# A change to a kernel

A Trainium2 kernel in Tile. Each change is traced through the code before it is run; then its result is given, and at the end why.

## The inputs

The reference program's inputs, by name, type and shape:

~~~text
L0_attn_x: float32 [16, 256, 256]
L0_attn_wq_codes: float32 [256, 2048]
L0_attn_wq_scales: float32 [8, 2048]
L0_attn_bq: float32 [2048]
L0_attn_wk_codes: float32 [256, 2048]
L0_attn_wk_scales: float32 [8, 2048]
L0_attn_bk: float32 [2048]
L0_attn_wv_codes: float32 [256, 2048]
L0_attn_wv_scales: float32 [8, 2048]
L0_attn_bv: float32 [2048]
L0_attn_wo_codes: float32 [2048, 256]
L0_attn_wo_scales: float32 [64, 256]
L0_attn_bo: float32 [256]
L0_ffn_gate_weight: float32 [64, 256]
L0_ffn_Wg: float32 [64, 176, 256]
L0_ffn_Wu: float32 [64, 176, 256]
L0_ffn_Wd: float32 [64, 256, 176]
L0_ffn_Sg: float32 [352, 256]
L0_ffn_Su: float32 [352, 256]
L0_ffn_Sd: float32 [256, 352]
~~~

## The kernel

This version passes the check below. Parts that the changes do not touch are left out, as marked.

~~~python
import math
from contextlib import ExitStack
import concourse.bass as bass
import concourse.tile as tile
from concourse import mybir
from concourse._compat import with_exitstack
from concourse.masks import make_identity, make_upper_triangular
F32 = mybir.dt.float32
F32R = mybir.dt.float32r
I32 = mybir.dt.int32
U32 = mybir.dt.uint32
AF = mybir.ActivationFunctionType
ALU = mybir.AluOpType
AX = mybir.AxisListType
PSUM = bass.MemoryType.PSUM
P = 128
B, S, D = 16, 256, 256
NH, HD = 16, 128
FEAT = NH * HD
T = B * S
NC = T // P
DC = D // P
# ... lines 23 to 25 left out
E, M, CAP, K = 64, 176, 96, 6
NG, TG, GS = 8, 3, 8
MH = M // 2
MS = 352
EPS = 1e-5
SC = 1.0 / math.sqrt(HD)
FLOOR = -87.3
EG = 4
CG = 4
MS_CH = [(0, 128), (128, 128), (256, 96)]
RW = D + 16
# ... lines 37 to 44 stand in the diff
    nc = tc.nc
    x_v = x.rearrange("(c p) d -> p c d", p=P)
    out_v = out.rearrange("(c p) d -> p c d", p=P)
    dram = ctx.enter_context(tc.tile_pool(name="dram", bufs=1, space=bass.MemoryType.DRAM))
    h_d = dram.tile([T, D], F32, name="h_d")
    hT_d = dram.tile([P, NC // CG, DC, CG * P], F32, name="hT_d")
    ovT_d = dram.tile([E, T], F32, name="ovT_d")
    buf_d = dram.tile([E * CAP, RW], F32, name="buf_d")
    y_ds = [dram.tile([T + CAP, D], F32, name=f"y{i}_d") for i in range(NY)]
    keep = ctx.enter_context(tc.tile_pool(name="keep", bufs=1))
    xs = keep.tile([P, NC, D], F32, name="xs")
    lastt = keep.tile([P, E], F32, name="lastt")
    ident = keep.tile([P, P], F32, name="ident")
    eps_t = keep.tile([P, 1], F32, name="eps_t")
    nc.vector.memset(eps_t, EPS)
    make_identity(nc, ident)
    def layer_stats(pool, src, n, tag, out):
        st = pool.tile([P, n, 6], F32, tag=f"{tag}st", name=f"{tag}st")
        mv = pool.tile([P, n, 2], F32, tag=f"{tag}mv", name=f"{tag}mv")
        for c in range(n):
            nc.vector.bn_stats(st[:, c, :], src[:, c, :])
            nc.vector.bn_aggr(mv[:, c, :], st[:, c, :])
            if c == 1 and n > 2:
                yield
        sd = pool.tile([P, n], F32, tag=f"{tag}sd", name=f"{tag}sd")
        rs = pool.tile([P, n], F32, tag=f"{tag}rs", name=f"{tag}rs")
        nc.scalar.activation(sd, mv[:, :, 1], AF.Sqrt, bias=eps_t)
        nc.vector.reciprocal(rs, sd)
        out[:] = mv, rs
        yield
    def attention(split):
        wt = F32R if split else F32
        nm_ = "a" if split else "b"
        ph1, ph0 = ExitStack(), ExitStack()
        rc = ph0.enter_context(tc.tile_pool(name="rc" + nm_, bufs=1, side="right"))
        psm = ph0.enter_context(tc.tile_pool(name="psm" + nm_, bufs=2, side="right", space=PSUM, reuse_waits="tile"))
        rt = None
        wp = ph1.enter_context(tc.tile_pool(name="wp" + nm_, bufs=1))
        cp = ph1.enter_context(tc.tile_pool(name="cp" + nm_, bufs=1))
        at = ph1.enter_context(tc.tile_pool(name="at" + nm_, bufs=2))
        ps = ph1.enter_context(tc.tile_pool(name="ps" + nm_, bufs=2, space=PSUM))
# ... lines 86 to 90 left out
        nc.vector.tensor_scalar(ones, tri0, 0.0, 1.0, ALU.mult, ALU.add)
# ... lines 92 to 94 left out
        nc.gpsimd.iota(base, [[CAP, E]], base=1, channel_multiplier=0, allow_small_or_imprecise_dtypes=True)
        tokid = rc.tile([P, NC], F32, name="tokid")
        nc.gpsimd.iota(tokid, [[P, NC]], base=0, channel_multiplier=1, allow_small_or_imprecise_dtypes=True)
        toki = rc.tile([P, NC], I32, name="toki")
        nc.gpsimd.iota(toki, [[P, NC]], base=0, channel_multiplier=1)
# ... lines 100 to 105 left out
        wk2 = stage.enter_context(tc.tile_pool(name="wk2" + nm_, bufs=2, side="right"))
# ... lines 107 to 110 left out
        from0 = wk2.tile([NR, HPG * P], F32, tag="scale", name="from0", bufs=4)
        nc.vector.tensor_scalar(from0, under, 0.0, None, ALU.is_ge)
        nc.vector.scalar_tensor_tensor(
            sel.rearrange("r k p -> r (k p)"), under, float(QB), from0, ALU.is_lt, ALU.mult
        )
        zero = cp.tile([P, 256], F32, name="zero")
        empty = cp.tile([CAP, RW], F32, name="empty")
        nc.gpsimd.memset(empty[:, D:RW], 0.0)
        nc.gpsimd.iota(empty[:, D : D + 1].bitcast(I32), [[0, 1]], base=T, channel_multiplier=1)
        nc.gpsimd.memset(empty[:, ME : ME + K], -1.0)
        FW = HPG * HD
        views = {
# ... lines 123 to 125 left out
            "wo": (wo.rearrange("(h p) d -> p h d", p=P), so),
        }
        ws, fetched = {}, {}
# ... lines 129 to 133 left out
        def fetch(nm, j):
            codes, scales = piece_of(nm, j)
            a, f = codes.shape[1] // 2, codes.shape[2]
            s = wk2.tile([NR, FW], F32, tag="scale", name=f"s{nm}{j}", bufs=4)[0 : scales.shape[0], 0:f]
            nc.sync.dma_start(s, scales)
            cs = []
            for i in range(2):
                c = wk2.tile([P, a, f], F32, tag="codes", name=f"c{nm}{j}_{i}", bufs=7)
                nc.sync.dma_start(c, codes[:, i * a : (i + 1) * a, :])
                cs.append(c.rearrange("p a f -> p (a f)"))
            fetched[nm, j] = cs, s
        def make_piece(nm, j, on_path):
            n, f = (HPG, D) if nm == "wo" else (DC, FW)
            ws[nm, j] = wp.tile([P, n, f], wt, tag=f"{nm}{j}", name=f"{nm}{j}")
            w = ws[nm, j].rearrange("p a f -> p (a f)")
            cs, s = fetched.pop((nm, j))
            r = s.shape[0]
            if split:
                sr = wk2.tile([NR, FW], F32R, tag="sr", name=f"sr{nm}{j}", bufs=1)[0:r, 0:f]
                nc.scalar.copy(sr, s)
                s = sr
            for i in range(2):
                half = slice(i * FW, (i + 1) * FW)
# ... lines 157 to 217 left out
        def in_stats(c0, n, finish=True):
            for c in range(c0, c0 + n):
                st = at.tile([P, 6], F32, tag="inst", name=f"inst{c}")
# ... lines 221 to 228 left out
        def norm_in(b):
            xn = at.tile([P, 2, D], F32, tag="xn", name=f"xn{b}")
            for c in range(2):
                n = 2 * b + c
                nc.vector.tensor_scalar(
                    xn[:, c, :], xs[:, n, :], in_mv[:, n, 0:1], in_rs[:, n : n + 1], ALU.subtract, ALU.mult
# ... lines 235 to 240 left out
            nc.scalar.copy(xnT[b][0], pt)
            if split:
                nc.vector.tensor_tensor(xnT[b][1], pt, xnT[b][0].bitcast(F32), ALU.subtract)
        vs = {}
        def project_v(b, j, c):
            if c == 0:
                vs[b, j] = at.tile([P, 2, FW], F32, tag="v", name=f"v{b}_{j}", bufs=2)
            pv = psm.tile([P, FW], F32, tag="misc", name=f"pv{b}_{j}_{c}")
            terms = [(x, dc) for dc in range(DC) for x in xnT[b]]
            for i, (x, dc) in enumerate(terms):
                nc.tensor.matmul(
                    pv, lhsT=x[:, dc, c * P : (c + 1) * P], rhs=ws["wv", j][:, dc, :],
                    start=i == 0, stop=i == len(terms) - 1,
                )
            nc.scalar.copy(vs[b, j][:, c, :], pv)
        qks, pexp, pT, oT = {}, {}, {}, {}
        marks = []
        def project_qk(b, h):
            j, o = h // HPG, (h % HPG) * HD
            pq = ps.tile([P, 2, S], F32, tag="qk", name=f"pq{b}_{h}")
            for m, w in enumerate((ws["wq", j], ws["wk", j])):
                terms = [(x, dc) for dc in range(DC) for x in xnT[b]]
                for i, (x, dc) in enumerate(terms):
# ... lines 264 to 267 left out
            qk = at.tile([P, 2, S], F32, tag="qk", name=f"qk{b}_{h}", bufs=3)
            marks[0:] = [nc.vector.tensor_tensor(qk, pq, bqk_t[:, h, :].unsqueeze(2).to_broadcast([P, 2, S]), ALU.add)]
            qks[b, h] = qk
        def scores(b, h):
            qk = qks.pop((b, h))
            sc = ps.tile([P, 2, S], F32, tag="sc", name=f"sc{b}_{h}")
            for c in range(2):
                nc.tensor.matmul(sc[:, c, :], lhsT=qk[:, 0, c * P : (c + 1) * P], rhs=qk[:, 1, :], start=True, stop=True)
            nm = at.tile([P, 2], F32, tag="nm", name=f"nm{b}_{h}")
            nc.vector.tensor_reduce(nm, sc, AX.X, ALU.max, negate=True)
            nms = at.tile([P, 2], F32, tag="nms", name=f"nms{b}_{h}")
            nc.vector.tensor_scalar_mul(nms, nm, SC)
            pe = at.tile([P, 2, S], F32, tag="pe", name=f"pe{b}_{h}", bufs=3)
            ssum = at.tile([P, 2], F32, tag="ssum", name=f"ssum{b}_{h}")
            for c in range(2):
                nc.scalar.activation(
                    pe[:, c, :], sc[:, c, :], AF.Exp, bias=nms[:, c : c + 1], scale=SC, accum_out=ssum[:, c : c + 1]
                )
            rs = at.tile([P, 2], F32, tag="rsum", name=f"rsum{b}_{h}")
            nc.vector.reciprocal(rs, ssum)
            for c in range(2):
                nc.vector.tensor_scalar_mul(pe[:, c, :], pe[:, c, :], rs[:, c : c + 1])
            pexp[b, h] = pe
        def turn(b, h):
            pe = pexp.pop((b, h))
            pt = ps.tile([P, 2, S], F32, tag="pt", name=f"pt{b}_{h}", bufs=1)
# ... lines 294 to 296 left out
            pT[b, h] = at.tile([P, 2, S], F32, tag="pT", name=f"pT{b}_{h}")
            nc.scalar.copy(pT[b, h], pt)
        def weigh(b, h):
            if h == 0:
                oT[b] = parts_of(at, [P, NH, S], "oT", f"oT{b}", 1)
            t = pT.pop((b, h))
            v, o = vs[b, h // HPG], (h % HPG) * HD
            po = ps.tile([P, S], F32, tag="o", name=f"po{b}_{h}", bufs=1)
            for kc in range(2):
                nc.tensor.matmul(po, lhsT=v[:, kc, o : o + HD], rhs=t[:, kc, :], start=kc == 0, stop=kc == 1)
            nc.vector.tensor_scalar_add(oT[b][0][:, h, :], po, bv_t[:, h : h + 1])
            if split:
                nc.vector.scalar_tensor_tensor(
                    oT[b][1][:, h, :], po, bv_t[:, h : h + 1], oT[b][0][:, h, :].bitcast(F32), ALU.add, ALU.subtract
                )
        att = {}
        def project_out(b):
            g = b // 2
            if b % 2 == 0:
                att[g] = rt.tile([P, CG, D], F32, tag="att", name=f"att{g}", bufs=1)
            o = oT.pop(b)
            for c in range(2):
                pp = psm.tile([P, D], F32, tag="misc", name=f"pp{b}_{c}")
                terms = [(x, h) for h in range(NH) for x in o]
                for i, (x, h) in enumerate(terms):
                    nc.tensor.matmul(
                        pp, lhsT=x[:, h, c * P : (c + 1) * P], rhs=ws["wo", h // HPG][:, h % HPG, :],
                        start=i == 0, stop=i == len(terms) - 1,
                    )
                nc.vector.tensor_tensor(att[g][:, (b % 2) * 2 + c, :], pp, bo_t, ALU.add)
        def last_tokens():
# ... lines 328 to 330 left out
            nc.vector.tensor_reduce(lf, pl, AX.X, ALU.max)
            li = rt.tile([E, 1], I32, name="li")
            nc.vector.tensor_copy(li, lf)
            hl = rt.tile([E, D], F32, name="hl")
            nc.gpsimd.indirect_dma_start(
                out=hl, out_offset=None, in_=h_d[:, :],
                in_offset=bass.IndirectOffsetOnAxis(ap=li[:, 0:1], axis=0),
                bounds_check=T - 1, oob_is_err=False,
            )
            hls.append(hl)
        hls = []
        def put_last():
            ins = nc.gpsimd.dma_start(buf_d.rearrange("(e c) d -> e c d", c=CAP)[:, CAP - 1, 0:D], hls[0])
            tc.declare_no_dep(ins.ins, group="scatter" + nm_, reason="the scatters fill no last slot")
            tc.add_to_no_dep_group("scatter" + nm_, ins.ins)
# ... lines 346 to 351 stand in the diff
                    yield range(c, c + 2)
            def tile_of(*shape, dt=F32, tag, bufs=1):
                t = rt.tile([P, CG * shape[0], *shape[1:]], dt, tag=tag, name=f"{tag}{c0}", bufs=bufs)
                return t[:, 0 : n * shape[0]]
# ... lines 356 to 362 stand in the diff
                for c in cs:
                    nc.vector.tensor_scalar(
                        a[:, c, :], a[:, c, :], mv[:, c, 0:1], rs[:, c : c + 1], ALU.subtract, ALU.mult
                    )
                if fine:
                    yield
            x1 = xs[:, c0 : c0 + n, :]
            nc.vector.tensor_add(x1, x1, a)
            yield
# ... lines 372 to 378 stand in the diff
                for c in cs:
                    nc.vector.tensor_scalar(
                        h[:, c, 0:D], x1[:, c, :], mv[:, c, 0:1], rs[:, c : c + 1], ALU.subtract, ALU.mult
                    )
                if fine and cs[0] == 0:
                    yield
            nc.gpsimd.dma_start(h_d.rearrange("(c p) d -> p c d", p=P)[:, c0 : c0 + n, :], h[:, :, 0:D])
            nc.vector.tensor_copy(h[:, :, D].bitcast(I32), toki[:, c0 : c0 + n])
            nc.vector.memset(h[:, :, MW + K : RW], 0.0)
            yield
            hT = rt.tile([P, DC, CG * P], F32, tag="hT", name=f"hT{c0}")[:, :, 0 : n * P]
            for dc in range(DC):
                pt = psm.tile([P, n * P], F32, tag="misc", name=f"hp{c0}_{dc}")
                for c in range(n):
                    nc.tensor.transpose(pt[:, c * P : (c + 1) * P], h[:, c, dc * P : (dc + 1) * P], ident)
                nc.scalar.copy(hT[:, dc, :], pt)
            nc.scalar.dma_start(hT_d[:, g, :, c1 * P : (c1 + n) * P], hT)
            yield
            pl = psm.tile([P, n, E], F32, tag="misc", name=f"pl{c0}")
            for c in range(n):
                for dc in range(DC):
                    nc.tensor.matmul(
                        pl[:, c, :], lhsT=hT[:, dc, c * P : (c + 1) * P], rhs=gate_t[:, dc, :],
                        start=dc == 0, stop=dc == DC - 1,
                    )
            mx = tile_of(1, tag="mx")
            nc.vector.tensor_reduce(mx, pl, AX.X, ALU.max)
            z = tile_of(1, E, tag="z")
# ... lines 407 to 418 stand in the diff
            gv = tile_of(1, 8, tag="gv")
            gi = tile_of(1, 8, dt=U32, tag="gi")
            for cs in halves():
                for c in cs:
                    nc.vector.max(gv[:, c, :], gm[:, c, :])
                    nc.vector.max_index(gi[:, c, :], gv[:, c, :], gm[:, c, :])
                if fine:
                    yield
            gf = tile_of(1, TG, tag="gf")
            nc.vector.tensor_copy(gf, gi[:, :, 0:TG])
            go = tile_of(1, TG, NG, tag="go")
            nc.vector.tensor_tensor(
                go, iota[:, 0:NG].unsqueeze(1).unsqueeze(1).to_broadcast([P, n, TG, NG]),
                gf.unsqueeze(3).to_broadcast([P, n, TG, NG]), ALU.is_equal,
            )
            gk = tile_of(1, NG, tag="gk")
            nc.vector.tensor_reduce(gk, go.rearrange("p c k g -> p c g k"), AX.X, ALU.add)
            gb = tile_of(1, NG, tag="gb")
            nc.vector.tensor_scalar(gb, gk, -FLOOR, FLOOR, ALU.mult, ALU.add)
            if fine:
                yield
            key = tile_of(1, E, tag="key")
            key4 = key.rearrange("p c (g s) -> p (c g) s", s=GS)
            nc.vector.scalar_tensor_tensor(
                key4, z.rearrange("p c (g s) -> p (c g) s", s=GS), FLOOR,
                gk.rearrange("p c g -> p (c g)").unsqueeze(2).to_broadcast([P, n * NG, GS]), ALU.max, ALU.mult,
            )
            nc.vector.tensor_tensor(
                key4, key4, gb.rearrange("p c g -> p (c g)").unsqueeze(2).to_broadcast([P, n * NG, GS]), ALU.add
            )
            yield
            kv = tile_of(1, 8, tag="kv")
            ki = tile_of(1, 8, dt=U32, tag="ki")
            for cs in halves():
                for c in cs:
                    nc.vector.max(kv[:, c, :], key[:, c, :])
# ... lines 455 to 466 stand in the diff
            nc.vector.tensor_tensor(
                oh, iota.unsqueeze(1).to_broadcast([P, n * 2, E]), k2.unsqueeze(2).to_broadcast([P, n * 2, E]), ALU.is_equal
            )
            oh4 = oh.rearrange("p (c k) e -> p c k e", k=2)
            if fine:
                yield
            for c in range(n):
                nc.vector.match_replace(key[:, c, :], kv[:, c, :], key[:, c, :], 1.0)
            if fine:
                yield
            mk = tile_of(1, E, dt=F32R, tag="mk")
# ... lines 478 to 484 stand in the diff
                nc.vector.tensor_add(runs[:, c + 1, :], runs[:, c, :].bitcast(F32), mkf[:, c, :])
                nc.vector.scalar_tensor_tensor(
                    lastt, mkf[:, c, :], tokid[:, c0 + c : c0 + c + 1], lastt, ALU.mult, ALU.max
                )
                if fine and c == 1:
                    yield
            nc.vector.tensor_copy(run, runs[:, n, :].bitcast(F32))
            pp = psm.tile([P, n, E], F32, tag="misc", name=f"pos{c0}")
            nc.tensor.matmul(pp, lhsT=ones, rhs=runs[:, 0:n, :], start=True, stop=False)
            nc.tensor.matmul(pp, lhsT=tri, rhs=mk, start=False, stop=True)
            pos = tile_of(1, E, tag="key")
# ... lines 496 to 501 stand in the diff
            num = tile_of(1, E, tag="z")
            nc.vector.tensor_tensor(num, pos, base.unsqueeze(1).to_broadcast([P, n, E]), ALU.add)
            nc.vector.tensor_tensor(num, num, low, ALU.mult)
            if fine:
                yield
            sv = tile_of(1, 8, tag="sv")
            for c in range(n):
                nc.vector.max(sv[:, c, :], num[:, c, :])
            ov = tile_of(1, 8, tag="ov")
            nc.vector.tensor_scalar(ov, sv, 0.0, far, ALU.is_equal, ALU.mult)
            si = tile_of(1, 8, dt=I32, tag="si", bufs=2)
            nc.vector.scalar_tensor_tensor(si, ov, -1.0, sv, ALU.add, ALU.add)
            for c in range(n):
                for k in range(K):
                    ins = nc.gpsimd.indirect_dma_start(
                        out=buf_d[:, :],
                        out_offset=bass.IndirectOffsetOnAxis(ap=si[:, c, k : k + 1], axis=0),
                        in_=h[:, c, :], in_offset=None,
                        bounds_check=E * CAP - 1, oob_is_err=False,
                    )
                    tc.declare_no_dep(ins.ins, group="scatter" + nm_, reason="no two write one row within the bound")
                    tc.add_to_no_dep_group("scatter" + nm_, ins.ins)
            if final:
                put_last()
            yield
            wov = tile_of(1, E, tag="z")
            nc.vector.tensor_tensor(wov, mkf, low, ALU.subtract)
            nc.vector.tensor_tensor(ez, ez, zr.unsqueeze(2).to_broadcast([P, n, E]), ALU.mult)
            nc.vector.tensor_tensor(wov, wov, ez, ALU.mult)
            pt = psm.tile([E, n * P], F32, tag="misc", name=f"wovp{c0}")
            for c in range(n):
                nc.tensor.transpose(pt[:, c * P : (c + 1) * P], wov[:, c, :], ident)
            yield
            ovT = rt.tile([P, DC, CG * P], F32, tag="hT", name=f"ovT{c0}")[0:E, 0, 0 : n * P]
            nc.scalar.copy(ovT, pt)
            nc.scalar.dma_start(ovT_d[:, c0 * P : (c0 + n) * P], ovT)
        def check_codes(n):
            todo = [(nm, j, i) for nm in views for j in range(NPC) for i in range(2)]
            if chks:
                nc.vector.tensor_tensor(bits, bits, chks.pop(), ALU.bitwise_or)
            if n < len(todo):
                nm, j, i = todo[n]
                codes = piece_of(nm, j)[0]
                a = codes.shape[1] // 2
                t = rt.tile([P, a, codes.shape[2]], F32, tag="chk", name=f"chk{nm}{j}_{i}")
                nc.sync.dma_start(t, codes[:, i * a : (i + 1) * a, :])
                chks.append(t.rearrange("p a f -> p (a f)").bitcast(I32))
        chks = []
        def find_bits():
# ... lines 551 to 553 left out
            nc.vector.tensor_reduce(f2[:, 0:1], bits, AX.X, ALU.max)
            nc.vector.tensor_reduce(f2[:, 1:2], sc_bits.rearrange("p a b -> p (a b)"), AX.X, ALU.max)
            f1 = cp.tile([P, 1], F32, name="f1")
            nc.vector.tensor_reduce(f1, f2, AX.X, ALU.max)
# ... lines 558 to 560 left out
            nc.vector.tensor_reduce(ff, pf, AX.X, ALU.max)
# ... lines 562 to 574 left out
        for i in range(n + 4):
            if i < n:
                b, h = steps[i]
                if later and later[0][0] == i:
                    make_piece(*later.pop(0)[1:], False)
                    if not later:
                        stage.close()
                        rt = ph0.enter_context(
                            tc.tile_pool(name="rt" + nm_, bufs=1, side="right", reuse_waits="tile")
                        )
                if 2 <= i < 8 or 18 <= i < 10 + NC:
                    with tc.issue_after(marks[0].ins):
                        in_stats(i if i < 8 else i - 10, 1, i in (7, 9 + NC))
# ... lines 588 to 598 left out
                project_v(bb, hh // HPG, (i % HPG) // 2)
            if 2 <= i <= n + 1:
                turn(*steps[i - 2])
            if i >= 4 and i % NH == 3:
                bb = i // NH - 1
                project_out(bb)
                if bb == B - 2:
                    routing.append(route(2 * bb, 2))
                elif bb % 2 == 1 and bb < B - 1:
                    routing.append(route(2 * bb - 2, CG))
            if 3 <= i <= n + 2:
# ... lines 610 to 618 stand in the diff
            for _ in r:
                pass
        ph1.close()
        return flag, route(NC - 2, 2), ph0
    def ffn(nm_, last_route, ph0):
        EN = mybir.EngineType
        ph2, ph3, ph4 = ExitStack(), ExitStack(), ExitStack()
        cp = ph2.enter_context(tc.tile_pool(name="cp2" + nm_, bufs=1, reuse_waits="tile"))
        ep = ph2.enter_context(tc.tile_pool(name="ep" + nm_, bufs=2, reuse_waits="tile"))
        ewp = ph3.enter_context(tc.tile_pool(name="ewp" + nm_, bufs=EWB, reuse_waits="tile"))
        ps = ph2.enter_context(tc.tile_pool(name="ps2" + nm_, bufs=2, space=PSUM, reuse_waits="tile"))
        eids = cp.tile([CAP, E], F32, name="eids")
        nc.gpsimd.iota(eids, [[1, E]], base=0, channel_multiplier=0, allow_small_or_imprecise_dtypes=True)
        last = cp.tile([CAP, 1], F32, name="last")
        nc.gpsimd.iota(last, [[0, 1]], base=0, channel_multiplier=1, allow_small_or_imprecise_dtypes=True)
        nc.vector.tensor_scalar(last, last, float(CAP - 1), None, ALU.is_equal)
        ol = cp.tile([E, D], F32, name="ol")
        sg_t = cp.tile([P, DC, MS], F32, name="sg_t")
        nc.sync.dma_start(sg_t, sgT.rearrange("(c p) m -> p c m", p=P))
        su_t = cp.tile([P, DC, MS], F32, name="su_t")
        nc.sync.dma_start(su_t, suT.rearrange("(c p) m -> p c m", p=P))
        sd_t = cp.tile([P, len(MS_CH), D], F32, name="sd_t")
        for i, (m0, m) in enumerate(MS_CH):
            nc.sync.dma_start(sd_t[0:m, i, :], sdT[m0 : m0 + m, :])
        hTs, aTs, gus = {}, {}, {}
# ... lines 644 to 659 stand in the diff
                aTs[g] = ep.tile([P, len(MS_CH), CG * P], F32, tag="aT", name=f"aT{g}")
            pg, pu = gus.pop((g, i))
            sg = ep.tile([P, CG * P], F32, tag="ssg", name=f"ssg{g}_{i}")
            nc.scalar.activation(sg[0:m, :], pg[0:m, :], AF.Silu)
            nc.vector.tensor_mul(aTs[g][0:m, i, :], sg[0:m, :], pu[0:m, :])
        def shared_out(po, g, c, start, stop):
            for i, (m0, m) in enumerate(MS_CH):
                nc.tensor.matmul(
# ... lines 668 to 681 stand in the diff
            w_g = ewp.tile([P, EG, DC, M], F32, tag="wg", name=f"wg{g}")
            nc.sync.dma_start(w_g, wg[:, g * EG : (g + 1) * EG])
            w_u = ewp.tile([P, EG, DC, M], F32, tag="wu", name=f"wu{g}")
            nc.sync.dma_start(w_u, wu[:, g * EG : (g + 1) * EG])
            w_d = ewp.tile([MH, EG, 2, D], F32, tag="wd", name=f"wd{g}")
# ... lines 687 to 712 stand in the diff
                pass
        ph0.close()
        xp = ph4.enter_context(tc.tile_pool(name="xp" + nm_, bufs=2, side="right", reuse_waits="tile"))
# ... lines 716 to 722 stand in the diff
            nc.vector.tensor_tensor(
                eq, bn[:, :, ME : ME + K],
                eids[:, g * EG : (g + 1) * EG].unsqueeze(2).to_broadcast([CAP, EG, K]), ALU.is_equal,
            )
            nc.vector.tensor_tensor(eq, eq, bn[:, :, MW : MW + K], ALU.mult)
            wcs[g] = xp.tile([CAP, EG], F32, tag="wc", name=f"wc{g}")
            nc.vector.tensor_reduce(wcs[g], eq, AX.X, ALU.add)
            nc.vector.tensor_scalar_add(wcs[g], wcs[g], last[:, 0:1])
        def rows_turn(e):
            bn, j = bns[e // EG], e % EG
            pt = pst.tile([P, DC, CAP], F32, tag="t", name=f"bp{e}")
            for dc in range(DC):
                nc.tensor.transpose(pt[:, dc, :], bn[:, j, dc * P : (dc + 1) * P], ident[0:CAP, 0:CAP])
            bTs[e] = xp.tile([P, DC, CAP], F32, tag="bT", name=f"bT{e}", bufs=3)
            nc.vector.tensor_copy(bTs[e], pt)
        def expert_in(e):
            g, j = e // EG, e % EG
            bT = bTs.pop(e)
            pg = ps.tile([CAP, 2, M], F32, tag="a", name=f"pg{e}", bufs=4)
            for m in range(2):
                for dc in range(DC):
                    nc.tensor.matmul(
                        pg[:, m, :], lhsT=bT[:, dc, :], rhs=wts[g][m][:, j, dc, :], start=dc == 0, stop=dc == DC - 1
                    )
            sg = xp.tile([CAP, M], F32, tag="sg", name=f"sg{e}")
            nc.scalar.activation(sg, pg[:, 0, :], AF.Silu)
            return sg, pg
        def expert_mul(e, sg, pg):
            prods[e] = xp.tile([CAP, M], F32, tag="prod", name=f"prod{e}")
            nc.vector.tensor_mul(prods[e], sg, pg[:, 1, :])
        def expert_turn(e):
            a = prods.pop(e)
            pt = pst.tile([MH, 2, CAP], F32, tag="t", name=f"ap{e}")
            for mc in range(2):
                nc.tensor.transpose(pt[:, mc, :], a[:, mc * MH : (mc + 1) * MH], ident[0:CAP, 0:CAP])
            acts[e] = xp.tile([MH, 2, CAP], F32, tag="act", name=f"act{e}")
            nc.vector.tensor_copy(acts[e], pt)
        def expert_out(e):
            g, j = e // EG, e % EG
            if j == 0:
                obs[g] = xp.tile([CAP, EG, D], F32, tag="ob", name=f"ob{g}", bufs=3)
            a = acts.pop(e)
            po = ps.tile([CAP, D], F32, tag="o", name=f"eo{e}")
            for mc in range(2):
# ... lines 767 to 779 stand in the diff
            rows_turn(0)
# ... lines 781 to 922 stand in the diff
    more = nc.values_load(flag[0:1, 0:1], min_val=0, max_val=1)
    with tc.If(more != 0):
        _, r, ph0 = attention(False)
        ffn("b", r, ph0)
def kernel(**inputs):
    import numpy as np
    import concourse.bacc as bacc
    from concourse.bass_utils import run_bass_kernel_spmd
    a = {k: np.asarray(v) for k, v in inputs.items()}
    A, F = "L0_attn_", "L0_ffn_"
    def experts_in(w):
        return w.reshape(E, M, DC, P).transpose(3, 0, 2, 1)
    arrays = {
        "x": a[A + "x"].reshape(T, D),
# ... lines 937 to 939 left out
        "wo": a[A + "wo_codes"], "so": a[A + "wo_scales"],
# ... lines 941 to 946 left out
        "wd": a[F + "Wd"].reshape(E, D, 2, MH).transpose(3, 0, 2, 1),
# ... lines 948 to 951 left out
    args = [
        nc.dram_tensor(k, v.shape, mybir.dt.from_np(v.dtype), kind="ExternalInput").ap() for k, v in arrays.items()
    ]
    args.append(nc.dram_tensor("out", (T, D), F32, kind="ExternalOutput").ap())
# ... lines 956 to 958 left out
    return r.results[0]["out"].reshape(B, S, D)
~~~

## The check

Each version is built for the chip and then run in the instruction-level simulator with its race detector on. The run must end, and the outputs must be finite and agree with the reference within bounds. A version can fail by a data race, a semaphore race, a deadlock, NaN or inf, wrong values, a read of memory that it has not written, or a refusal by the build. The simulator fills memory that was never written with NaN and refuses most reads of bytes that still belong to an earlier tile. Tile gives a tile its slot at its first write; tiles of one tag take their slots in the order in which the code first writes them, while other ready work may be reordered; a deadlock over slots is found when the kernel is built. The race detector takes semaphore waits and drains, with what follows from them, as order. Queue order serves between TensorE's matmuls and transposes, except in the row-tile case below; on another engine it does not order a compute instruction's write after an earlier compute instruction's read, whatever the distance. It also counts as data races, when nothing orders them, two engines on one PSUM bank and 32-partition quadrant, reads included; two matmuls from different row tiles of one tiling mode into one bank and quadrant; and two Pool instructions in which different Q7 cores both read or both write the same 16 partitions, the cores being counted from each operand's start partition. A wait on an engine's compute instruction covers its earlier compute instructions. Most reads of SBUF or PSUM bytes last written under another tensor's name are refused, padding included.

## Change 1, to the kernel above

~~~diff
--- before.py
+++ after.py
@@ -37,8 +37,10 @@
 ME, MW = D + 1, D + 1 + K
 EWB = 5
 NY = 3
+EY = 44
 SG0 = NC // CG // 2
 LOW = 0xFFF
+BARRIER = (2, 2, 0, 1, 2, 2, 2, 1)
 MANT = 0x7FFFFF
 @with_exitstack
 def block_kernel(ctx, tc, x, wq, sq, wk, sk, wv, sv, wo, so, bqk, bv, bo, gateT, wg, wu, wd, sgT, suT, sdT, out):
@@ -346,6 +348,7 @@
         def route(c0, n):
             g, c1 = c0 // CG, c0 % CG
             final = c0 + n == NC
+            mid = c0 + n <= NC - CG
             fine = c0 + n <= NC - 2 * CG
             def halves():
                 for c in range(0, n, 2):
@@ -356,7 +359,7 @@
             a = att[g][:, c1 : c1 + n, :]
             out = []
             for _ in layer_stats(rt, a, n, "n2", out):
-                if fine:
+                if mid:
                     yield
             mv, rs = out
             for cs in halves():
@@ -372,7 +375,7 @@
             h = tile_of(1, RW, tag="h", bufs=2)
             out = []
             for _ in layer_stats(rt, x1, n, "n3", out):
-                if fine:
+                if mid:
                     yield
             mv, rs = out
             for cs in halves():
@@ -407,12 +410,6 @@
             nc.vector.tensor_tensor(z, pl, mx.unsqueeze(2).to_broadcast([P, n, E]), ALU.subtract)
             ez = tile_of(1, E, tag="ez")
             nc.scalar.activation(ez, z, AF.Exp)
-            if fine:
-                yield
-            zs = tile_of(1, tag="zs")
-            nc.vector.tensor_reduce(zs, ez, AX.X, ALU.add)
-            zr = tile_of(1, tag="zr")
-            nc.vector.reciprocal(zr, zs)
             yield
             gm = tile_of(1, NG, tag="gm")
             nc.vector.tensor_reduce(gm, z.rearrange("p c (g s) -> p c g s", s=GS), AX.X, ALU.max)
@@ -455,12 +452,6 @@
                     nc.vector.max_index(ki[:, c, :], kv[:, c, :], key[:, c, :])
                 if fine:
                     yield
-            ek = tile_of(1, 8, tag="ek")
-            nc.scalar.activation(ek, kv, AF.Exp)
-            nc.vector.tensor_tensor(
-                h[:, :, MW : MW + K], ek[:, :, 0:K], zr.unsqueeze(2).to_broadcast([P, n, K]), ALU.mult
-            )
-            nc.vector.tensor_copy(h[:, :, ME : ME + K], ki[:, :, 0:K])
             k2 = tile_of(2, tag="k2")
             nc.vector.tensor_copy(k2.rearrange("p (c k) -> p c k", k=2), ki[:, :, K:8])
             oh = tile_of(2, E, tag="oh")
@@ -478,7 +469,8 @@
             mkf = mk.bitcast(F32)
             nc.vector.scalar_tensor_tensor(mk, key, 0.5, oh4[:, :, 0, :], ALU.is_ge, ALU.subtract)
             nc.vector.tensor_tensor(mk, mkf, oh4[:, :, 1, :], ALU.subtract)
-            yield
+            if not final:
+                yield
             runs = rt.tile([P, CG + 1, E], F32R, tag="runs", name=f"runs{c0}")
             nc.vector.tensor_copy(runs[:, 0, :], run)
             for c in range(n):
@@ -496,6 +488,16 @@
             nc.scalar.copy(pos, pp)
             if final:
                 last_tokens()
+            ek = tile_of(1, 8, tag="ek")
+            nc.scalar.activation(ek, kv, AF.Exp)
+            zs = tile_of(1, tag="zs")
+            nc.vector.tensor_reduce(zs, ez, AX.X, ALU.add)
+            zr = tile_of(1, tag="zr")
+            nc.vector.reciprocal(zr, zs)
+            nc.vector.tensor_tensor(
+                h[:, :, MW : MW + K], ek[:, :, 0:K], zr.unsqueeze(2).to_broadcast([P, n, K]), ALU.mult
+            )
+            nc.vector.tensor_copy(h[:, :, ME : ME + K], ki[:, :, 0:K])
             yield
             low = tile_of(1, E, tag="low")
             nc.vector.scalar_tensor_tensor(low, pos, float(CAP - 1), mkf, ALU.is_lt, ALU.mult)
@@ -610,9 +612,9 @@
                 weigh(*steps[i - 3])
             if routing and next(routing[0], 0) == 0:
                 routing.pop(0)
-            if split and i >= 64 and i % 4 == 0:
-                check_codes((i - 64) // 4)
-            if split and i == 208:
+            if split and i >= 88 and i % 4 == 0:
+                check_codes((i - 88) // 4)
+            if split and i == 232:
                 with tc.issue_after(marks[0].ins):
                     flag = find_bits()
         for r in routing:
@@ -644,16 +646,16 @@
         def load_h(g):
             hTs[g] = ep.tile([P, DC, CG * P], F32, tag="hT", name=f"hs{g}")
             nc.scalar.dma_start(hTs[g], hT_d[:, g])
-        def shared_in(g, i):
+        def shared_in(g, i, ws=(0, 1)):
             m0, m = MS_CH[i]
-            gus[g, i] = []
-            for w in (sg_t, su_t):
+            for w in ws:
+                w = (sg_t, su_t)[w]
                 pg = ps.tile([P, CG * P], F32, tag="a", name=f"sp{g}_{i}", bufs=4)
                 for dc in range(DC):
                     nc.tensor.matmul(
                         pg[0:m, :], lhsT=w[:, dc, m0 : m0 + m], rhs=hTs[g][:, dc, :], start=dc == 0, stop=dc == DC - 1
                     )
-                gus[g, i].append(pg)
+                gus.setdefault((g, i), []).append(pg)
         def shared_act(g, i):
             m = MS_CH[i][1]
             if i == 0:
@@ -668,14 +670,17 @@
                     po, lhsT=aTs[g][0:m, i, c * P : (c + 1) * P], rhs=sd_t[0:m, i, :],
                     start=start and i == 0, stop=stop and i == len(MS_CH) - 1,
                 )
-        def shared_put(g):
-            s = ep.tile([P, CG, D], F32, tag="ssg2", name=f"s{g}", bufs=1)
-            for c in range(0, CG, 2):
-                po = ps.tile([P, 2, D], F32, tag="o", name=f"so{g}_{c}")
-                for i in range(2):
-                    shared_out(po[:, i, :], g, c + i, True, True)
-                nc.scalar.copy(s[:, c : c + 2, :], po)
-            nc.scalar.dma_start(y_ds[0][g * CG * P : (g + 1) * CG * P].rearrange("(c p) d -> p c d", p=P), s)
+        ss = {}
+        def shared_put(g, c):
+            if c == 0:
+                ss[g] = ep.tile([P, CG, D], F32, tag="ssg2", name=f"s{g}", bufs=1)
+            s = ss[g]
+            po = ps.tile([P, 2, D], F32, tag="o", name=f"so{g}_{c}")
+            for i in range(2):
+                shared_out(po[:, i, :], g, c + i, True, True)
+            nc.scalar.copy(s[:, c : c + 2, :], po)
+            if c and g < SG0:
+                nc.scalar.dma_start(y_ds[0][g * CG * P : (g + 1) * CG * P].rearrange("(c p) d -> p c d", p=P), s)
         NG_ = E // EG
         wts, bns, bTs, wcs, prods, acts, obs = {}, {}, {}, {}, {}, {}, {}
         def load_group(g):
@@ -687,26 +692,36 @@
             nc.sync.dma_start(w_d, wd[:, g * EG : (g + 1) * EG])
             wts[g] = (w_g, w_u, w_d)
         def shared_steps():
-            units = [(g, i) for g in range(SG0) for i in range(len(MS_CH))]
-            for n, (g, i) in enumerate(units):
-                shared_in(g, i)
-                yield
-                if n >= 1:
-                    shared_act(*units[n - 1])
-                if i == 0 and 1 <= g < SG0 - 1:
-                    load_h(g + 1)
-                if i == 1 and g >= 1:
+            late = []
+            for g in range(SG0):
+                for i in range(len(MS_CH)):
+                    shared_in(g, i, (0,))
                     yield
-                    shared_put(g - 1)
-            shared_act(*units[-1])
-            shared_put(SG0 - 1)
+                    shared_in(g, i, (1,))
+                    for f in late:
+                        f()
+                    late = [lambda g=g, i=i: shared_act(g, i)]
+                    if i == 0 and 1 <= g < SG0 - 1:
+                        load_h(g + 1)
+                    yield
+                    if i == 1 and g >= 1:
+                        for c in range(0, CG, 2):
+                            shared_put(g - 1, c)
+                            yield
+            shared_act(SG0 - 1, len(MS_CH) - 1)
+            yield
+            for c in range(0, CG, 2):
+                shared_put(SG0 - 1, c)
         with tc.manual_schedule(engines={EN.PE, EN.DVE, EN.Activation, EN.SP}):
             load_h(0)
             load_h(1)
             for g in range(EWB):
                 load_group(g)
             sh = shared_steps()
-            next(sh)
+            for fill in BARRIER:
+                for _ in range(fill):
+                    next(sh)
+                next(last_route, None)
             for _ in last_route:
                 next(sh, None)
             for _ in sh:
@@ -716,7 +731,8 @@
         pst = ph4.enter_context(tc.tile_pool(name="pst" + nm_, bufs=2, side="right", space=PSUM, reuse_waits="tile"))
         def load_buf(g):
             bns[g] = xp.tile([CAP, EG, RW], F32, tag="bn", name=f"bn{g}", bufs=5)
-            nc.gpsimd.dma_start(bns[g], buf_d.rearrange("(g j c) d -> g c j d", j=EG, c=CAP)[g])
+            q = nc.gpsimd if g < 4 else nc.sync
+            q.dma_start(bns[g], buf_d.rearrange("(g j c) d -> g c j d", j=EG, c=CAP)[g])
         def slot_weights(g):
             bn = bns[g]
             eq = xp.tile([CAP, EG, K], F32, tag="eq", name=f"eq{g}")
@@ -767,13 +783,21 @@
                 nc.tensor.matmul(po, lhsT=a[:, mc, :], rhs=wts[g][2][:, j, mc, :], start=mc == 0, stop=mc == 1)
             nc.scalar.mul(obs[g][:, j, :], po, wcs[g][:, j : j + 1])
             nc.gpsimd.indirect_dma_start(
-                out=y_ds[e % NY][:, :],
+                out=y_ds[e % (NY if e < EY else 2)][:, :],
                 out_offset=bass.IndirectOffsetOnAxis(ap=bns[g][:, j, D : D + 1].bitcast(I32), axis=0),
                 in_=obs[g][:, j, :], in_offset=None,
                 bounds_check=T + CAP - 1, oob_is_err=True, compute_op=ALU.add,
             )
             if j == EG - 1:
                 nc.scalar.dma_start(ol[g * EG : (g + 1) * EG, :], obs[g][CAP - 1 : CAP, :, :])
+        G = SG0 + 1
+        ends = [0, G, 1, G + 1, 2, G + 2, 3, SG0]
+        pieces = {0: [(G + 1, 1)], 1: [(G + 1, 2)], 2: [(G + 2, 0), (G + 2, 1)], 3: [(G + 2, 2)]}
+        y2s = {}
+        def load_y2(g):
+            t = xp.tile([P, EG * RW], F32, tag="bn", name=f"y2_{g}", bufs=5)
+            y2s[g] = t[:, 0 : CG * D].rearrange("p (c d) -> p c d", d=D)
+            nc.sync.dma_start(y2s[g], y_ds[2][g * CG * P : (g + 1) * CG * P].rearrange("(c p) d -> p c d", p=P))
         with tc.manual_schedule():
             for g in range(4):
                 load_buf(g)
@@ -781,142 +805,126 @@
             rows_turn(1)
             slot_weights(0)
             load_h(SG0)
-            load_h(SG0 + 1)
+            load_h(G)
             for e in range(E + 2):
                 g, j = e // EG, e % EG
                 if e + 2 < E:
                     rows_turn(e + 2)
                 if e < E:
                     sg, pg = expert_in(e)
+                else:
+                    shared_in(G, e - E)
+                if e in (24, 32, 40):
+                    shared_in(SG0, (e - 24) // 8)
                 if 1 <= e <= E:
                     expert_turn(e - 1)
                 if e < E:
                     expert_mul(e, sg, pg)
+                else:
+                    if e > E:
+                        shared_act(G, 0)
+                if e in (25, 33, 41):
+                    shared_act(SG0, (e - 25) // 8)
+                    if e == 41:
+                        load_h(G + 1)
+                if e in (46, 54):
+                    shared_put(SG0, (e - 46) // 4)
                 if j == 2 and g + 1 < NG_:
                     slot_weights(g + 1)
                 if e >= 2:
                     expert_out(e - 2)
-                if j == 3 and g >= 1 and g + 3 < NG_:
-                    load_buf(g + 3)
-                if j == 1 and g >= 1 and g + EWB - 1 < NG_:
-                    load_group(g + EWB - 1)
-                if e >= E:
-                    shared_in(SG0, e - E)
-                    if e > E:
-                        shared_act(SG0, 0)
-            ph4.close()
+                if j == 1 and g >= 1:
+                    if g + 3 < NG_:
+                        load_buf(g + 3)
+                    if g + EWB - 1 < NG_:
+                        load_group(g + EWB - 1)
+                    if g + 3 > NG_ and g < NG_:
+                        load_y2(ends[g + 2 - NG_])
             ph3.close()
-            yp = ph2.enter_context(tc.tile_pool(name="yp" + nm_, bufs=6, reuse_waits="tile"))
-            loaded, ysum, stat = {}, {}, {}
+            yp = ph2.enter_context(tc.tile_pool(name="yp" + nm_, bufs=8, reuse_waits="tile"))
+            loaded, stat = {}, {}
             def load_y(g):
                 r = slice(g * CG * P, (g + 1) * CG * P)
-                ys = [yp.tile([P, CG, D], F32, tag=f"y{i}", name=f"y{i}_{g}") for i in range(NY)]
-                for i in range(NY):
+                ys = [yp.tile([P, CG, D], F32, tag=f"y{i}", name=f"y{i}_{g}") for i in range(2)]
+                for i in range(2):
                     nc.sync.dma_start(ys[i], y_ds[i][r].rearrange("(c p) d -> p c d", p=P))
                 ovT = yp.tile([E, CG * P], F32, tag="ovT", name=f"ovT{g}")
                 nc.sync.dma_start(ovT, ovT_d[:, r])
+                if g not in y2s:
+                    load_y2(g)
                 loaded[g] = ovT, ys
-            def sum_y(g):
+            def sum_y(g, parts):
                 ys = loaded[g][1]
-                ysum[g] = yp.tile([P, CG, D], F32, tag="y", name=f"y{g}")
-                nc.gpsimd.tensor_add(ysum[g], ys[0], ys[1])
-                return lambda: nc.vector.tensor_add(ysum[g], ysum[g], ys[2])
+                for c, n in parts:
+                    r = slice(c, c + n)
+                    nc.gpsimd.tensor_add(ys[0][:, r, :], ys[0][:, r, :], ys[1][:, r, :])
+                    nc.vector.tensor_add(ys[0][:, r, :], ys[0][:, r, :], y2s[g][:, r, :])
+                    if g == SG0:
+                        nc.vector.tensor_add(ys[0][:, r, :], ys[0][:, r, :], ss[g][:, r, :])
             def put_out(g, c):
-                ovT, y = loaded[g][0], ysum[g]
+                ovT, y = loaded[g][0], loaded[g][1][0]
                 po = ps.tile([P, 2, D], F32, tag="o", name=f"ov{g}_{c}")
                 for i in range(2):
-                    if g >= SG0:
+                    if g > SG0:
                         shared_out(po[:, i, :], g, c + i, True, False)
                     nc.tensor.matmul(
-                        po[:, i, :], lhsT=ovT[:, (c + i) * P : (c + i + 1) * P], rhs=ol, start=g < SG0, stop=True
+                        po[:, i, :], lhsT=ovT[:, (c + i) * P : (c + i + 1) * P], rhs=ol, start=g <= SG0, stop=True
                     )
                 return lambda: nc.vector.tensor_tensor(y[:, c : c + 2, :], y[:, c : c + 2, :], po, ALU.add)
-            def take_stats(chunks, tag):
-                n = len(chunks)
-                st = yp.tile([P, n, 6], F32, tag=f"st{tag}", name=f"st{tag}_{chunks[0]}", bufs=2)
-                mv = yp.tile([P, n, 2], F32, tag=f"mv{tag}", name=f"mv{tag}_{chunks[0]}", bufs=2)
-                for i, (g, c) in enumerate(chunks):
-                    nc.vector.bn_stats(st[:, i, :], ysum[g][:, c, :])
+            def take_stats(g, c0, n):
+                st = yp.tile([P, n, 6], F32, tag=f"st{n}", name=f"st{g}_{c0}", bufs=2)
+                mv = yp.tile([P, n, 2], F32, tag=f"mv{n}", name=f"mv{g}_{c0}", bufs=2)
+                for i in range(n):
+                    nc.vector.bn_stats(st[:, i, :], loaded[g][1][0][:, c0 + i, :])
                     nc.vector.bn_aggr(mv[:, i, :], st[:, i, :])
-                return chunks, mv
-            def factors(parts, tag):
-                for i, (chunks, mv) in enumerate(parts):
-                    n = len(chunks)
-                    rs = yp.tile([P, n], F32, tag=f"rs{tag}{i}", name=f"rs{tag}{i}_{chunks[0]}", bufs=2)
-                    nc.scalar.activation(rs, mv[:, :, 1], AF.Sqrt, bias=eps_t)
-                    stat[chunks[0]] = rs
-                for i, (chunks, mv) in enumerate(parts):
-                    n = len(chunks)
-                    rs = stat.pop(chunks[0])
-                    nc.vector.reciprocal(rs, rs)
-                    nb = yp.tile([P, n], F32, tag=f"nb{tag}{i}", name=f"nb{tag}{i}_{chunks[0]}", bufs=2)
-                    nc.vector.scalar_tensor_tensor(nb, mv[:, :, 0], -1.0, rs, ALU.mult, ALU.mult)
-                    for j, c in enumerate(chunks):
-                        stat[c] = rs[:, j : j + 1], nb[:, j : j + 1]
-            def norm_out(g, c, n, eng):
-                y = ysum[g][:, c : c + n, :]
+                rs = yp.tile([P, n], F32, tag=f"rs{n}", name=f"rs{g}_{c0}", bufs=2)
+                nc.scalar.activation(rs, mv[:, :, 1], AF.Sqrt, bias=eps_t)
+                stat[g, c0] = rs, mv
+            def norm_out(g, c0, n, eng):
+                y = loaded[g][1][0][:, c0 : c0 + n, :]
+                rs, mv = stat.pop((g, c0))
+                nc.vector.reciprocal(rs, rs)
+                nb = yp.tile([P, n], F32, tag=f"nb{n}", name=f"nb{g}_{c0}", bufs=2)
+                nc.vector.scalar_tensor_tensor(nb, mv[:, :, 0], -1.0, rs, ALU.mult, ALU.mult)
                 for i in range(n):
-                    rs, nb = stat.pop((g, c + i))
-                    nc.scalar.activation(y[:, i, :], y[:, i, :], AF.Identity, bias=nb, scale=rs)
-                eng.tensor_add(y, y, xs[:, g * CG + c : g * CG + c + n, :])
-                nc.sync.dma_start(out_v[:, g * CG + c : g * CG + c + n, :], y)
-            for k in range(3):
-                load_y(k)
-                load_y(SG0 + k)
-            shared_in(SG0, 2)
-            shared_act(SG0, 1)
-            shared_in(SG0 + 1, 0)
-            shared_act(SG0, 2)
-            load_h(SG0 + 2)
-            shared_act(SG0 + 1, 0)
-            for f in (sum_y(0), sum_y(SG0)):
-                f()
-            for k in range(SG0):
-                g, l, last = SG0 + k, k, k == SG0 - 1
-                nx = g + 1 if g + 1 < NC // CG else None
-                nn = g + 2 if g + 2 < NC // CG else None
-                sums = [] if last else [sum_y(l + 1), sum_y(g + 1)]
-                add = [put_out(l, 0), put_out(l, 2)]
-                if nx:
-                    shared_in(nx, 1)
+                    nc.scalar.activation(y[:, i, :], y[:, i, :], AF.Identity, bias=nb[:, i : i + 1], scale=rs[:, i : i + 1])
+                eng.tensor_add(y, y, xs[:, g * CG + c0 : g * CG + c0 + n, :])
+                nc.sync.dma_start(out_v[:, g * CG + c0 : g * CG + c0 + n, :], y)
+            whole, halves = [(0, CG)], [(0, 2), (2, 2)]
+            for g in ends[0:5]:
+                load_y(g)
+            shared_in(G, 2)
+            shared_act(G, 1)
+            load_h(G + 2)
+            shared_in(G + 1, 0)
+            shared_act(G, 2)
+            sum_y(ends[0], whole)
+            for n, g in enumerate(ends):
+                last = n == len(ends) - 1
+                nx = ends[n + 1] if not last else None
+                add = [put_out(g, 0), put_out(g, 2)]
+                if n == 0:
+                    shared_act(G + 1, 0)
+                for u in pieces.get(n, []):
+                    shared_in(*u)
+                if last:
+                    add[0]()
+                    take_stats(g, 0, 2)
+                    norm_out(g, 0, 2, nc.gpsimd)
+                    add[1]()
+                    take_stats(g, 2, 2)
+                    norm_out(g, 2, 2, nc.vector)
+                    continue
                 for f in add:
                     f()
-                parts = [take_stats([(l, c) for c in range(CG)], "l")]
-                if nx:
-                    shared_act(nx, 1)
-                if last:
-                    factors(parts, "l")
-                    parts = []
-                    norm_out(l, 0, CG, nc.gpsimd)
-                add = put_out(g, 0)
-                if nx:
-                    shared_in(nx, 2)
-                add()
-                if last:
-                    factors([take_stats([(g, 0), (g, 1)], "g")], "g")
-                    norm_out(g, 0, 2, nc.gpsimd)
-                if nx:
-                    shared_act(nx, 2)
-                put_out(g, 2)()
-                if last:
-                    factors([take_stats([(g, 2), (g, 3)], "g")], "g")
-                    norm_out(g, 2, 2, nc.vector)
-                    continue
-                if nn:
-                    shared_in(nn, 0)
-                parts.append(take_stats([(g, c) for c in range(CG)], "g"))
-                if nn:
-                    shared_act(nn, 0)
-                    if nn + 1 < NC // CG:
-                        load_h(nn + 1)
-                factors(parts, "m")
-                for f in sums:
-                    f()
-                if k + 3 < SG0:
-                    load_y(l + 3)
-                    load_y(g + 3)
-                norm_out(l, 0, CG, nc.gpsimd)
+                for u in pieces.get(n - 1, []):
+                    shared_act(*u)
+                take_stats(g, 0, CG)
+                if n + 5 < len(ends):
+                    load_y(ends[n + 5])
+                sum_y(nx, halves if n + 2 == len(ends) else whole)
                 norm_out(g, 0, CG, nc.gpsimd)
+            ph4.close()
             ph2.close()
     flag, r, ph0 = attention(True)
     ffn("a", r, ph0)
~~~

### Trace

1. The hunks, in order.
 - Constants: `EY = 44`, `BARRIER`.
 - `route`: `mid` gates the `layer_stats` yields. `zs`, `zr`, `ek` and the writes to `h[:, :, MW...]` and `h[:, :, ME...]` move to after `pos`. One yield goes when `final`.
 - `check_codes` starts at i = 88, `find_bits` at 232.
 - `shared_in` takes `ws`, with tag "a" (4 PSUM banks). `shared_put` takes `c`, keeps `ss`, and stores only for `g < SG0`.
 - `shared_steps` has new yields, driven by `BARRIER`.
 - `load_buf` uses SP from g = 4. Scatters use two y buffers from e = 44.
 - `load_y2` puts y2 in tag "bn". Group SG0's shared part moves into the expert loop.
 - The tail walks `ends`. `yp` has bufs=8 without tags "y2" and "y". `ph4` closes late.

2. Constants: NC = 32, CG = 4, 8 groups, SG0 = 4, G = 5, `ends = [0,5,1,6,2,7,3,4]`. Each group occurs once.

3. `route` order. Are kv, ki, ez, h intact at the later reads? `pos` takes tag "key", whose old tile is last read by the `mk` line. kv, ki and ez have tags of their own. `num` takes "z", last read when key was built. The scatters `in_=h[:, c, :]` still follow all h writes: D+1 to D+12 by the moved lines, D+13 to D+15 by `memset(h[:, :, MW + K : RW], 0.0)`. `zr` is written before `wov` uses it. Closed.

4. Does `route` outlast its window, so that `att` (bufs=1) is wanted too early? A fine group yields 5 up to the residual, 4 to the memset, then hT, ez, three in the group choice, key, two for kv, two around `match_replace`, mk, runs, ek, num, scatter and wov: 25, under 32 steps. Group 6 (c0 = 24) is mid but not fine: 13 yields, from i = 227, with the next `project_out` at 243. It has ended by then. Closed.

5. The check of codes: i = 88, 92, ..., 232 gives n = 0 to 36, the same span as 64 to 208. 232 is below the 256 main steps. FW is at most one bank's 512 columns (`pv` is [P, FW]). The line with NPC is left out, but the span is unchanged, so whatever completed before completes now.

6. `BARRIER` sums to 12 bare `next(sh)` calls. `shared_steps` yields 6 for g = 0 and 8 for each of g = 1 to 3, plus 1: 31. No StopIteration. The final route yields after x1, memset, hT, ez, key, ek, scatter and wov: eight, matching eight entries; the following `for` finishes it.

7. `shared_steps`, tag "a": at (0,1) the pair of (0,0) is live, w=0 makes three, w=1 four, then `late` runs `shared_act(0, 0)`. It never exceeds 4. `shared_put(g-1, c)` at (g,1) follows `shared_act(g-1, 2)`, run at (g,0). aT has two slots: aT[2] is first written at (2,1), after aT[0]'s puts at (1,1). The final act is called explicitly and not twice. Closed.

8. SG0 in the expert loop. `shared_in(SG0, i)` runs at e = 24, 32, 40 and its act at 25, 33, 41. At e = 24 pg24 and the pair are three tiles, and pg25 a fourth; pg26 comes after the mul of 24. `load_h(G + 1)` at 41 reuses hT of SG0, last read at e = 40. `shared_put` runs at 46 (c = 0) and 54 (c = 2), after the act of 41. `ss[4]` waits only for the store of `ss[3]`. Rows of group 4 in `y_ds[0]` now get their shared part from `nc.vector.tensor_add(... ss[g][:, r, :])`, and `put_out` uses `start=g <= SG0`. It is counted once. The store is skipped, as for g >= SG0 before.

9. y buffers. With `e % (NY if e < EY else 2)` the last scatter into `y_ds[2]` is e = 41. `load_y2` runs at e = 57 (g = 14, ends[0]) and 61 (ends[1]). The read of that DRAM tile carries a dependency on its writers, and no writer follows. Every expert still lands in one of the three, all summed in `sum_y`.

10. Tag "bn", 5 slots. `load_buf(g + 3)` at e = 4g+1 follows `expert_out(4g - 1)`, so group g-1 is finished: g to g+3 are live. At e = 57 only bns[14], bns[15] are live. The five y2 tiles of `ends[0:5]` fit once those are read by e = 65. `load_y(ends[n+5])` wants the y2 slot of ends[n], read by `sum_y` in trip n-1 or before the loop. A y2 tile is [P, 1088] fp32, 4352 bytes as bn; only columns 0 to 1023 are read, and the DMA writes them on all 128 partitions. No stale read.

11. The SP `load_buf`: does the change of queue lose an order? The Trainium skill's DMA page says that two DMAs are ordered only by a completion semaphore, not by queue. Tile puts in the waits by access, and buf_d's reads lie outside the "scatter" group, so nothing rested on the Pool queue. Closed.

12. Tail acts. `shared_in(G,0)` at e = 64, `(G,1)` at 65 with `shared_act(G,0)`, then (G,2), act (G,1), (6,0), act (G,2). n=0: act (6,0), in (6,1). n=1: `put_out(5)` has all of aT[5]; in (6,2), act (6,1). n=2: in (7,0), (7,1), then act (6,2). n=3: `put_out(6)` has all three; in (7,2), act (7,0), (7,1). n=4: act (7,2). n=5: `put_out(7)`. aT[7] takes aT[5]'s slot, released at n=1. hT[7] takes hT[5]'s, released by `shared_in(G, 2)`.

13. Does n=2 deadlock? (6,2) holds two "a" slots while (7,0) takes two and (7,1) wants two more, whose release is written later by `shared_act(6, 2)`. PE waits there. ACT reaches that Silu after the activations of `norm_out(5)`; DVE reaches the mul after the adds on `put_out(1)`. Those po matmuls precede `shared_in` on PE, so nothing waits on the stalled PE instruction. As per-engine orders there is no cycle. Whether the builder accepts a first write whose slot is released later in the text is not printed; `manual_schedule(engines={...})` takes a set of engines, which suggests per-engine order. This stays the main risk.

14. yp and statistics. y0, y1, ovT have 8 buffers for 8 groups, so no reuse. `sum_y` adds ys[1] on Pool in place, then y2 on DVE; both are SBUF. `take_stats` keys `(g, c0)` match `norm_out`'s pops. For the last group `halves` covers 0-1 and 2-3. Rebinding `last` to a bool comes after every `slot_weights` call. po pairs fit tag "o" (2); a later `start` in a bank finds the earlier half's group already finished.

15. Space at the tail: keep 33,600; cp2 10,016; ep 28,672; yp 81,920 plus under 1,000; xp about 40,960, now held open. The sum is about 196,000 bytes, against about 212,992 usable. The expert phase's pools are unchanged in size. PSUM is 6 banks in ps2 and 2 in pst. Closed.

16. Weighing. No unordered access, missing write or double count was found. The riskiest new access is the pair of "a" tiles for (7,1) at n=2. It is closed by `shared_act(*u)` for `pieces[1]`, which needs nothing that PE issues later. The forecast is a pass, with a slot deadlock at build as the likeliest alternative.

Verdict before the run: it passes the check (chance of passing: 73 in 100).

### Result

The version passed the check.

## Why change 1 passed

A near version read memory that it had not written, or went out of bounds:

~~~text
RuntimeError: Attempt to read data for sbuf tensor aT7_17020 (id: 2954) accessed memory that's potentially conflicting with
  - aT5_16763 (line 662, id: 2903)
~~~

From that version to this one:

~~~diff
--- before.py
+++ after.py
@@ -793,5 +793,5 @@
         G = SG0 + 1
         ends = [0, G, 1, G + 1, 2, G + 2, 3, SG0]
-        pieces = {0: (G + 1, 1), 1: (G + 1, 2), 2: (G + 2, 0), 3: (G + 2, 1), 4: (G + 2, 2)}
+        pieces = {0: [(G + 1, 1)], 1: [(G + 1, 2)], 2: [(G + 2, 0), (G + 2, 1)], 3: [(G + 2, 2)]}
         y2s = {}
         def load_y2(g):
@@ -906,6 +906,6 @@
                 if n == 0:
                     shared_act(G + 1, 0)
-                if n in pieces:
-                    shared_in(*pieces[n])
+                for u in pieces.get(n, []):
+                    shared_in(*u)
                 if last:
                     add[0]()
@@ -918,6 +918,6 @@
                 for f in add:
                     f()
-                if n - 1 in pieces:
-                    shared_act(*pieces[n - 1])
+                for u in pieces.get(n - 1, []):
+                    shared_act(*u)
                 take_stats(g, 0, CG)
                 if n + 5 < len(ends):
~~~

The weakest place is the third chunk of `aT[7]`. Trip n = 5 of `ends` is group 7, and `put_out(7, 0)` calls `shared_out`, which reads chunks 0 to 2 of `aT[7]`. That call stands at the top of the trip, ahead of the `shared_act` of `pieces[n - 1]`.

This version keeps it right with `2: [(G + 2, 0), (G + 2, 1)], 3: [(G + 2, 2)]`. The `shared_in` of (7, 2) falls at n = 3 and its `shared_act` at n = 4, one trip before the read.

The near version had `4: (G + 2, 2)`, so `shared_act` of (7, 2) came at n = 5, after the matmuls of `put_out(7, ...)` in the code. `aT` has two buffers, so `aT[7]` sits in the slot of `aT[5]`, and chunk 2 still held bytes last written as `aT5`. The message names that pair, `aT7_17020` and `aT5_16763`.

The rule, most reads of bytes last written under another tensor's name are refused, comes from the check and the message; the trip order comes from the code.

Doubling up at n = 2 makes `shared_in` of (7, 1) need "a" slots that `shared_act` of (6, 2) frees later in the text. The passing run shows that the build accepts this.

On a chip. No chip run of this version is shown, and a pass in the simulator leaves that open.

The trace in hindsight. The forecast was right. Step 12 decided it: "n=4: act (7,2). n=5: `put_out(7)`", together with "aT[7] takes aT[5]'s slot", is the very order the near version broke. No conclusion here is false, but step 4 holds a fine group's `att` to the wrong window: the next `att` is first written by `project_out` 16 steps later, not 32, and 25 yields outlast that. It is safe because `att` is last read by `nc.vector.tensor_add(x1, x1, a)`, before the fifth yield.

Recounted: 25 yields for a fine group, 13 for group 6, eight for the final route, 31 for `shared_steps`, and 40,960 bytes for `xp` all hold.

Step 13 rested on a guess about the builder, a first write whose slot is freed later in the text. The pass settles that doubt for n = 2 and for the like case at n = 3, where (7, 2) waits on `shared_act` of (7, 0). Step 16 ranked that slot wait highest, while the thinner margin was the one trip closed in step 12.

To carry over. When a software-pipelined loop is re-ordered, list for each group the trip that writes its last chunk and the trip, and the place within it, that reads the whole tile. The write must come earlier in the code, above all where the tile reuses an older tile's slot.
